# A change to a kernel

A Trainium2 kernel in raw Bass. Each change is traced through the code before it is run; then its result is given, and at the end why.

## The inputs

From the reference program:

~~~python
kernel_name = 'mk_gnn_resnorm_d1_gnn_r8_10d2af'
~~~

The reference program's inputs, by name, type and shape:

~~~text
x: float32 [6250, 256]
src: int32 [206250]
dst: int32 [206250]
edge_attr_16: float32 [206250, 16]
edge_attr_4: float32 [206250, 4]
L0_gnn_W_up0: float32 [64, 64]
L0_gnn_W_up1: float32 [64, 64]
L0_gnn_M1: float32 [16, 64]
L0_gnn_M2: float32 [64, 64]
L0_gnn_M3: float32 [64, 64]
L0_gnn_M4: float32 [64, 256]
L0_gnn_W_lin0: float32 [64, 64]
L0_gnn_W_lin1: float32 [64, 64]
L0_gnn_Wsc0: float32 [64, 64]
L0_gnn_Wsc1: float32 [64, 64]
L0_gnn_Wc0: float32 [64, 5]
L0_gnn_Wc1: float32 [64, 4]
L0_gnn_WB0: float32 [64, 64]
L0_gnn_WB1: float32 [64, 64]
L0_gnn_gamma0: float32 [64]
L0_gnn_beta0: float32 [64]
L0_gnn_gamma1: float32 [64]
~~~

## The kernel

This version passes the check below. Parts that the changes do not touch are left out, as marked.

~~~python
from contextlib import ExitStack
import concourse.bass as bass
from concourse import mybir
P = 128
C = 64
COMP = 4
F = COMP * C
R = 16
N = 6250
E = 206250
G = 4
U = 4
W = 32
SETCOLS = G // 2 * P
PAIRCOLS = 2 * SETCOLS
# ... lines 16 to 21 stand in the diff
CH = 200
CHUNKS = HALF // CH
UPT = 5
XRING = 4
OUTRING = 3
UPCHUNKS = NODES // (UPT * P)
NTILES = HALF // P
RING = 5
# ... lines 30 to 36 stand in the diff
f32 = mybir.dt.float32
f32r = mybir.dt.float32r
i32 = mybir.dt.int32
u32 = mybir.dt.uint32
ALU = mybir.AluOpType
ACT = mybir.ActivationFunctionType
# ... lines 43 to 54 stand in the diff
     (2, 3, 0), (3, 3, 1), (2, 2, 2), (3, 2, 3)),
)
STARTS = SCHEDULE[0][:4]
STOPS = SCHEDULE[1][-4:]
def build(nc, x_pairs, x_sets, src, dst, sh, rbf, w, out):
    up_table = nc.dram_tensor("up_table", (NODES, F), f32, kind="Internal").ap()
    with ExitStack() as whole:
        def sb(name, shape, dt=f32, ctx=whole):
            return ctx.enter_context(nc.sbuf_tensor(name, shape, dt))
        def sem(name):
            return whole.enter_context(nc.semaphore(name))
        wts = sb("wts", [P, 11, P])
        m1d = sb("m1d", [2 * R, P])
        m4 = sb("m4", [P, F])
        wc0 = sb("wc0", [P, 5])
        wc1 = sb("wc1", [P, 4])
        gamma0 = sb("gamma0", [P, 1])
        beta0 = sb("beta0", [P, 1])
        gamma1 = sb("gamma1", [P, 1])
        ident = sb("ident", [P, P])
        pair = sb("pair", [P, P])
        eps = sb("eps", [P, 1])
        fold = sb("fold", [P, W])
        acc = sb("acc", [P, 2, ACCW])
        x_all = sb("x_all", [P, COMP, HALF])
        with ExitStack() as edges:
            src_all = sb("src_all", [P, TILES], u32, edges)
            rel = sb("rel", [P, TILES], f32, edges)
            sh_all = sb("sh_all", [P, TILES, COMP], f32, edges)
            start_row = sb("start_row", [1, GROUPS], i32, edges)
            passes = sb("passes", [1, 1], i32, edges)
            columns = sb("columns", [P, W], f32, edges)
            rbf_first = sb("rbf_first", [2 * R, 2, PAIRCOLS], f32, edges)
            sh_loaded = sem("sh_loaded")
            prepare(nc, w, x_pairs, src, dst, sh, rbf, rbf_first, wts, m1d, m4, wc0, wc1, gamma0, beta0, gamma1, ident, pair,
                    fold, eps, acc, up_table, src_all, rel, sh_all, start_row, passes, columns, sh_loaded, sem)
            edge_phase(nc, edges, rbf, rbf_first, x_sets, x_all, up_table, m1d, m4, wts, fold, acc, src_all, rel, sh_all,
                       start_row, passes, columns, sh_loaded, sem)
        with ExitStack() as nodes:
            node_phase(nc, nodes, x_all, wts, wc0, wc1, gamma0, beta0, gamma1, ident, pair, eps, acc, out, sem)
def prepare(nc, w, x_pairs, src, dst, sh, rbf, rbf_first, wts, m1d, m4, wc0, wc1, gamma0, beta0, gamma1, ident, pair, fold, eps,
            acc, up_table, src_all, rel, sh_all, start_row, passes, columns, sh_loaded, sem):
# ... lines 97 to 107 left out
    moved = sem("up_moved")
# ... lines 109 to 112 left out
    blocks = GROUPS // TBLOCK
    lo, hi = slice(0, C), slice(C, 2 * C)
    LOWEST, SPREAD, HIGHEST = 2, 4, 8
    with ExitStack() as ctx:
        def sb(name, shape, dt=f32):
            return ctx.enter_context(nc.sbuf_tensor(name, shape, dt))
        xin = sb("xin", [P, XRING, 2, UPT * P])
        up_out = sb("up_out", [P, OUTRING, UPT, F])
        dst_i = sb("dst_i", [P, TILES], i32)
        iota_i = sb("iota_i", [P, W], i32)
        low = sb("low", [P, GROUPS])
        low_t = sb("low_t", [TBLOCK, blocks])
        low_b = sb("low_b", [TBLOCK, blocks, P])
        start = sb("start", [P, GROUPS])
# ... lines 127 to 129 left out
        up_ps = ctx.enter_context(nc.psum_tensor("up_ps", [P, 2, UPT + 1, F], f32))
        window_ps = ctx.enter_context(nc.psum_tensor("window_ps", [P, 2, 512], f32))
        rows = up_table.rearrange("(p n) f -> p n f", p=P)
        block = ctx.enter_context(nc.Block())
        @block.sync
        def _(sp):
            def load(c):
                if c >= XRING:
                    sp.wait_ge(product, c - XRING + 1)
                sp.dma_start(xin[:, c % XRING], x_pairs[:, c]).then_inc(x_loaded[c % XRING], 16)
            sp.wait_ge(up_cleared, 1)
            for tile, a, b in ((UP_A, "W_up0", "W_up1"), (UP_B, "W_up1", "W_up1")):
                sp.dma_start(wts[lo, tile, lo], w[a]).then_inc(up_weights, 16)
                sp.dma_start(wts[hi, tile, hi], w[b]).then_inc(up_weights, 16)
            load(0)
            sp.dma_start(dst_i[:, :], dst).then_inc(dst_loaded, 16)
            for c in range(1, UPCHUNKS):
                load(c)
            sp.dma_start(src_all[:, :], src).then_inc(src_loaded, 16)
            for g in range(2):
                sp.dma_start(rbf_first[:, g, :], rbf[g]).then_inc(src_loaded, 16)
            sp.wait_ge(src_loaded, 48)
        @block.tensor
        def _(pe):
            def multiply(c):
                pe.wait_ge(x_loaded[c % XRING], c // XRING * 16 + 16)
                if c >= 2:
                    pe.wait_ge(moved, c - 1)
                for t in range(UPT):
                    nc.tensor.matmul(up_ps[:, c % 2, t, 0:P], xin[:, c % XRING, 0, t * P:(t + 1) * P],
                                     wts[:, UP_A, :], start=True, stop=True)
                    last = nc.tensor.matmul(up_ps[:, c % 2, t, P:2 * P], xin[:, c % XRING, 1, t * P:(t + 1) * P],
                                            wts[:, UP_B, :], start=True, stop=True)
                last.then_inc(product, 1)
# ... lines 164 to 168 left out
            for k in range(blocks):
                last = nc.tensor.transpose(window_ps[0:TBLOCK, 0, k * P:(k + 1) * P],
                                           low[:, k * TBLOCK:(k + 1) * TBLOCK], ident[:, :])
            last.then_inc(transposed, 1)
# ... lines 173 to 175 left out
            for k in range(blocks):
                last = nc.tensor.matmul(window_ps[:, 1, k * TBLOCK:(k + 1) * TBLOCK], low_b[:, k, :],
                                        ident[0:TBLOCK, 0:TBLOCK], start=True, stop=True)
            last.then_inc(transposed, 1)
            for c in range(4, UPCHUNKS):
# ... lines 181 to 184 left out
        def _(act):
            for c in range(UPCHUNKS):
# ... lines 187 to 189 left out
                nc.scalar.activation(up_out[:, c % OUTRING], up_ps[:, c % 2, 0:UPT, :], ACT.Identity).then_inc(moved, 1)
                act.wait_ge(moved, c + 1)
                act.dma_start(rows[:, c * UPT:(c + 1) * UPT, :], up_out[:, c % OUTRING]).then_inc(stored[c % OUTRING], 16)
            act.dma_start(sh_all[:, :, :], sh).then_inc(sh_loaded, 16)
            for b in range(OUTRING):
                act.wait_ge(stored[b], 16 * -(-(UPCHUNKS - b) // OUTRING))
        @block.gpsimd
        def _(pool):
            nc.gpsimd.iota(iota_i[:, :], pattern=[[1, W]], base=0, channel_multiplier=0).then_inc(iota_made, 1)
            nc.gpsimd.memset(ident[:, :], 0.0).then_inc(zeroed, 1)
            nc.gpsimd.memset(pair[:, :], 0.0).then_inc(zeroed, 1)
# ... lines 201 to 209 left out
            for r in range(2):
                put(m1d[r * R:(r + 1) * R, r * C:(r + 1) * C], w["M1"])
            for tile, name in ((M2D, "M2"), (M3D, "M3"), (WB0D, "WB0"), (WB1D, "WB1"), (SC0D, "Wsc0"),
                               (SC1D, "Wsc1")):
                put(wts[lo, tile, lo], w[name])
                put(wts[hi, tile, hi], w[name])
            put(wts[lo, LIN0_LO, lo], w["W_lin0"])
            put(wts[lo, LIN1_LO, lo], w["W_lin1"])
            put(wts[hi, LIN1_HI, lo], w["W_lin1"])
# ... lines 219 to 223 left out
            for n, shift in enumerate((0, C, -C)):
                nc.gpsimd.affine_select(out=pair[:, :], in_=pair[:, :], compare_op=ALU.not_equal, fill=1.0,
                                        base=shift, pattern=[[-1, P]], channel_multiplier=1).then_inc(made, 1)
                pool.wait_ge(made, n + 2)
            for n in range(P // W):
                nc.gpsimd.affine_select(out=fold[:, :], in_=fold[:, :], compare_op=ALU.not_equal, fill=1.0,
                                        base=-W * n, pattern=[[-1, W]], channel_multiplier=1).then_inc(made, 1)
                pool.wait_ge(made, n + 5)
        @block.vector
        def _(dve):
            count = [0]
            def step(ins):
                count[0] += 1
                ins.then_inc(done, 1)
                dve.wait_ge(done, count[0])
            nc.vector.memset(wts[:, UP_A:UP_B + 1, :], 0.0).then_inc(up_cleared, 1)
            nc.vector.memset(wts[:, UP_B + 1:, :], 0.0).then_inc(cleared, 1)
            nc.vector.memset(m1d[:, :], 0.0).then_inc(cleared, 1)
# ... lines 242 to 246 left out
            step(nc.vector.tensor_reduce(low[:, :], rel[:, :].rearrange("p (g t) -> p g t", t=G), X, ALU.min))
            assert count[0] == LOWEST
            dve.wait_ge(transposed, 1)
            step(nc.vector.tensor_reduce(low_t[:, :],
                                         window_ps[0:TBLOCK, 0, :].rearrange("g (k p) -> g k p", p=P), X, ALU.min))
            step(nc.vector.tensor_copy(low_b[:, :, :], low_t[:, :].unsqueeze(2).broadcast_to([TBLOCK, blocks, P])))
            assert count[0] == SPREAD
            nc.vector.memset(acc[:, :, :], 0.0)
            dve.wait_ge(transposed, 2)
            step(nc.vector.tensor_copy(start[:, :], window_ps[:, 1, 0:GROUPS]))
            step(nc.vector.tensor_copy(start_row[:, :], start[0:1, :]))
            rel3 = rel[:, :].rearrange("p (g t) -> p g t", t=G)
            step(nc.vector.tensor_tensor(rel3, rel3, start[:, :].unsqueeze(2).broadcast_to([P, GROUPS, G]),
                                         ALU.subtract))
            step(nc.vector.tensor_reduce(high[:, :], rel[:, :], X, ALU.max))
            assert count[0] == HIGHEST
            dve.wait_ge(weights, 16 * 29)
            nc.vector.tensor_scalar(m4[:, 3 * C:4 * C], m4[:, 3 * C:4 * C], 3.0 ** -0.5, None,
                                    ALU.mult).then_inc(scaled, 1)
            dve.wait_ge(transposed, 3)
            step(nc.vector.tensor_reduce(high_1[:, :], window_ps[0:1, 0, 0:P], X, ALU.max))
            step(nc.vector.tensor_copy(high_i[:, 0:1], high_1[:, :]))
# ... lines 269 to 279 stand in the diff
    xg = sb("xg", [P, U, G, F])
# ... lines 281 to 291 stand in the diff
    gathered = [sem(f"gathered{b}") for b in range(U)]
    idx_staged = sem("idx_staged")
    gather_gate = sem("gather_gate")
    tile_gate = sem("tile_gate")
    x_all_loaded = sem("x_all_loaded")
    mlp_product = sem("mlp_product")
    mlp_active = sem("mlp_active")
    radial_ready = sem("radial_ready")
    columns_made = sem("columns_made")
    onehot_made = sem("onehot_made")
    shot_made = sem("shot_made")
    prod_ready = sem("prod_ready")
    summed = sem("summed")
    moved = sem("moved")
    folded = sem("folded")
    added = sem("added")
    per_pass = [*rbf_loaded, x_all_loaded, idx_staged, gather_gate, tile_gate, mlp_product, mlp_active, radial_ready, columns_made,
                onehot_made, shot_made, prod_ready, summed, moved, folded, added]
    n_passes = nc.values_load(passes[0:1, 0:1], min_val=1, max_val=N // W + 1)
    with nc.Fori(0, n_passes) as k:
        earlier = k * (16 * G * (GROUPS // U))
# ... lines 313 to 415 stand in the diff
                    nc.vector.tensor_tensor(
# ... lines 417 to 428 stand in the diff
                        o[:, :, 0:5:4, :], rad[:, :, 0:2 * C].rearrange("p t (s c) -> p t s c", c=C),
                        rows[:, :, 0:C].unsqueeze(2).broadcast_to([P, G, 2, C]), ALU.mult)
                    nc.vector.tensor_tensor(
                        o[:, :, 1:4, :], rad[:, :, 2 * C:3 * C].unsqueeze(2).broadcast_to([P, G, 3, C]),
                        vector_rows, ALU.mult)
# ... lines 434 to 504 stand in the diff
                            else:
                                o = o.rearrange("n (s c) -> n s c", c=C)[:, 0:harmonic + 1:harmonic, :]
                                terms = terms[:, 4 + harmonic:3:-harmonic, :]
                            last = nc.tensor.matmul(o, shot[:, b, tile, harmonic, :], terms,
# ... lines 509 to 554 stand in the diff
            @block.vector
            def _(dve):
                nc.vector.tensor_scalar(rel[:, :], rel[:, :], float(-W), None, ALU.add)
                nc.vector.tensor_scalar(start_row[:, :], start_row[:, :], float(W), float(N), ALU.add, ALU.min)
def node_phase(nc, ctx, x_all, wts, wc0, wc1, gamma0, beta0, gamma1, ident, pair, eps, acc, out, sem):
    def sb(name, shape, dt=f32):
        return ctx.enter_context(nc.sbuf_tensor(name, shape, dt))
    o_all = sb("o_all", [P, COMP, HALF])
    sums = sb("sums", [P, 2, CHUNKS])
    tot = sb("tot", [P, 4])
    stat = sb("stat", [P, 12])
    dense_phase(nc, wts, wc0, wc1, x_all, o_all, sums, acc, sem)
    norm_scales(nc, gamma0, beta0, gamma1, pair, eps, o_all, sums, tot, stat, sem)
    finish(nc, x_all, o_all, stat, ident, eps, out, sem)
def dense_phase(nc, wts, wc0, wc1, x_all, o_all, sums, acc, sem):
    a_ready = sem("a_ready")
    squares = sem("squares")
    lines = sem("lines")
    poly = sem("poly")
# ... lines 574 to 576 left out
    with ExitStack() as ctx:
        def sb(name, shape):
            return ctx.enter_context(nc.sbuf_tensor(name, shape, f32))
        sq = sb("sq", [P, 2, COMP, CH])
        line = sb("line", [P, 2, 2, CH])
        vv = sb("vv", [P, 2, CH])
        q = sb("q", [P, 2, 2, CH])
        basis = sb("basis", [P, 2, COMP, CH])
        junk = sb("junk", [P, 2, 3, CH])
        a_ps = ctx.enter_context(nc.psum_tensor("a_ps", [P, 2, COMP, 256], f32))
        o_ps = ctx.enter_context(nc.psum_tensor("o_ps", [P, 2, COMP, 256], f32))
        block = ctx.enter_context(nc.Block())
        @block.tensor
        def _(pe):
            def linear(i, b):
                j = i * 2 + b
                if not first(j, 2):
                    pe.wait_ge(b_ready, j - 1)
                for k in range(COMP):
                    wide = (LIN0_LO, LIN1_HI, LIN1_LO, LIN1_HI)[k]
                    for s in range(2):
                        node = j * CH + s * HALF
                        last = nc.tensor.matmul(a_ps[s * C:(s + 1) * C, b, k, 0:CH], wts[:, wide, 0:C],
                                                acc[:, k // 2, node:node + CH], start=True, stop=True)
                last.then_inc(a_ready, 1)
            def outputs(i, b):
                j = i * 2 + b
                if not first(j, 2):
                    pe.wait_ge(o_moved, j - 1)
                pe.wait_ge(b_ready, j + 1)
                for k in range(COMP):
                    nc.tensor.matmul(o_ps[:, b, k, 0:CH], wts[:, SC1D if k else SC0D, :],
                                     x_all[:, k, bass.ds(j * CH, CH)], start=True, stop=False)
                    last = nc.tensor.matmul(o_ps[:, b, k, 0:CH], wts[:, WB1D if k else WB0D, :],
                                            basis[:, b, k, :], start=False, stop=True)
                last.then_inc(o_ready, 1)
            for b in range(2):
                linear(0, b)
            for i in range(CHUNKS // 2):
                for b in range(2):
                    if i < CHUNKS // 2 - 1:
# ... lines 618 to 620 left out
        def _(act):
            def read(i, b):
                j = i * 2 + b
                act.wait_ge(a_ready, j + 1)
                if not first(j, 2):
                    act.wait_ge(b_ready, j - 1)
                nc.scalar.activation(sq[:, b], a_ps[:, b, :, 0:CH], ACT.Square).then_inc(squares, 1)
                for n, wc in enumerate((wc0, wc1)):
                    last = nc.scalar.activation(line[:, b, n, :], a_ps[:, b, 0, 0:CH], ACT.Identity,
                                                bias=wc[:, 0:1], scale=wc[:, 1:2])
                last.then_inc(lines, 1)
            def move(i, b):
                j = i * 2 + b
                act.wait_ge(o_ready, j + 1)
                nc.scalar.activation(o_all[:, 0, bass.ds(j * CH, CH)], o_ps[:, b, 0, 0:CH], ACT.Identity,
                                     accum_out=sums[:, 0, bass.ds(j, 1)])
                nc.scalar.activation(o_all[:, 1:COMP, bass.ds(j * CH, CH)], o_ps[:, b, 1:COMP, 0:CH], ACT.Identity)
                if not first(j, 2):
                    act.wait_ge(o_moved, j - 1)
                nc.scalar.activation(junk[:, b], o_ps[:, b, 1:COMP, 0:CH], ACT.Square,
                                     accum_out=sums[:, 1, bass.ds(j, 1)]).then_inc(o_moved, 1)
            def step(i):
                for b in range(2):
                    read(i, b)
                    move(i - 1, b)
# ... lines 646 to 648 left out
            with act.Fori(2, CHUNKS // 2) as i:
                step(i)
            for b in range(2):
                move(CHUNKS // 2 - 1, b)
        @block.vector
        def _(dve):
            def step(i, b):
                j = i * 2 + b
                dve.wait_ge(squares, j + 1)
                nc.vector.tensor_tensor(vv[:, b], sq[:, b, 1], sq[:, b, 2], ALU.add).then_inc(poly, 1)
                dve.wait_ge(lines, j + 1)
                nc.vector.scalar_tensor_tensor(q[:, b, 0], sq[:, b, 0], wc0[:, 3:4], line[:, b, 0], ALU.mult, ALU.add)
                dve.wait_ge(poly, j * 5 + 1)
                nc.vector.tensor_tensor(vv[:, b], vv[:, b], sq[:, b, 3], ALU.add)
                nc.vector.scalar_tensor_tensor(q[:, b, 1], sq[:, b, 0], wc1[:, 2:3], line[:, b, 1], ALU.mult, ALU.add)\
                  .then_inc(poly, 1)
                dve.wait_ge(poly, j * 5 + 2)
                nc.vector.scalar_tensor_tensor(q[:, b, 0], vv[:, b], wc0[:, 4:5], q[:, b, 0], ALU.mult, ALU.add)\
                  .then_inc(poly, 1)
                nc.vector.scalar_tensor_tensor(q[:, b, 1], vv[:, b], wc1[:, 3:4], q[:, b, 1], ALU.mult, ALU.add)\
                  .then_inc(poly, 1)
                dve.wait_ge(poly, j * 5 + 3)
                nc.vector.tensor_tensor(q[:, b, 0], a_ps[:, b, 0, 0:CH], q[:, b, 0], ALU.mult).then_inc(poly, 1)
                dve.wait_ge(poly, j * 5 + 4)
                if not first(j, 2):
                    dve.wait_ge(o_ready, j - 1)
                nc.vector.tensor_tensor(basis[:, b, 1:COMP, :], a_ps[:, b, 1:COMP, 0:CH],
                                        q[:, b, 1].unsqueeze(1).broadcast_to([P, 3, CH]), ALU.mult)
                dve.wait_ge(poly, j * 5 + 5)
                nc.vector.scalar_tensor_tensor(basis[:, b, 0, :], vv[:, b], wc0[:, 2:3], q[:, b, 0], ALU.mult, ALU.add)\
                  .then_inc(b_ready, 1)
# ... lines 680 to 685 left out
def norm_scales(nc, gamma0, beta0, gamma1, pair, eps, o_all, sums, tot, stat, sem):
# ... lines 687 to 689 left out
    with ExitStack() as ctx:
# ... lines 691 to 695 left out
        def _(dve):
            count = [0]
            def step(ins):
                count[0] += 1
                ins.then_inc(dve_step, 1)
                dve.wait_ge(dve_step, count[0])
# ... lines 702 to 715 left out
        def _(pe):
            pe.wait_ge(dve_step, 2)
            nc.tensor.matmul(ps[:, 0:2], pair[:, :], part[:, 0:2], start=True, stop=True).then_inc(pe_step, 1)
            pe.wait_ge(act_step, 2)
            pe.wait_ge(dve_step, 4)
            nc.tensor.matmul(ps[:, 2:3], pair[:, :], part[:, 2:3], start=True, stop=True).then_inc(pe_step, 1)
# ... lines 722 to 730 left out
def finish(nc, x_all, o_all, stat, ident, eps, out, sem):
# ... lines 732 to 744 left out
    with ExitStack() as ctx:
        y = ctx.enter_context(nc.sbuf_tensor("y", [P, RING, COMP, P], f32))
        st = ctx.enter_context(nc.sbuf_tensor("st", [P, RING, 2, 6], f32))
        mv = ctx.enter_context(nc.sbuf_tensor("mv", [P, RING, 2, 2], f32))
# ... lines 749 to 751 left out
        res = ctx.enter_context(nc.sbuf_tensor("res", [P, RING, 2, F], f32))
        y_ps = ctx.enter_context(nc.psum_tensor("y_ps", [P, RING, 2, F], f32))
        block = ctx.enter_context(nc.Block())
        @block.vector
        def _(dve):
            def vectors(i, b):
# ... lines 758 to 761 left out
                nc.vector.scalar_tensor_tensor(y[:, b, 1:COMP, :], o_all[:, 1:COMP, cols],
                                               stat[:, SCALE1:SCALE1 + 1], x_all[:, 1:COMP, cols],
                                               ALU.mult, ALU.add).then_inc(y1_made, 1)
            def statistics(i, b):
                dve.wait_ge(y_turned, i * RING + b + 1)
                for s in range(2):
                    last = nc.vector.bn_stats(st[:, b, s, :], y_ps[:, b, s, :])
                last.then_inc(ln_stats, 1)
            def moments(i, b):
                dve.wait_ge(ln_stats, i * RING + b + 1)
                dve.sem_inc(ln_gate, 1)
                for s in range(2):
                    last = nc.vector.bn_aggr(mv[:, b, s, :], st[:, b, s, :])
                last.then_inc(ln_moments, 1)
# ... lines 776 to 782 left out
            def step(i, b, ahead=True):
                statistics(i, b)
                if not first(i * RING + b):
                    inverses(*step_at(i, b, -1, RING))
                if ahead:
                    vectors(*step_at(i, b, 2, RING))
                if not first(i * RING + b):
                    shifts(*step_at(i, b, -1, RING))
                moments(i, b)
# ... lines 792 to 803 left out
        def _(pool):
            def scalars(i, b):
                g = i * RING + b
                pool.wait_ge(y0_scaled, g + 1)
                nc.gpsimd.tensor_tensor(y[:, b, 0, :], y[:, b, 0, :], x_all[:, 0, bass.ds(g * P, P)],
                                        ALU.add).then_inc(y0_made, 1)
# ... lines 810 to 815 left out
        def _(act):
# ... lines 817 to 826 left out
            def results(i, b):
# ... lines 828 to 831 left out
                for s in range(2):
                    last = nc.scalar.activation(res[:, b, s, :], y_ps[:, b, s, :], ACT.Identity,
                                                bias=shift[:, b, s:s + 1], scale=rstd[:, b, s:s + 1])
                last.then_inc(res_made, 1)
            def step(i, b, ahead=True):
                if ahead:
                    scale(*step_at(i, b, 3, RING))
                square_root(i, b)
                if not first(i * RING + b):
                    results(*step_at(i, b, -1, RING))
# ... lines 842 to 852 left out
        def _(pe):
            def step(i, b):
                g = i * RING + b
                pe.wait_ge(y0_made, g + 1)
                pe.wait_ge(y1_made, g + 1)
                if not first(g, RING):
                    pe.wait_ge(res_made, g - RING + 1)
                vector = y_ps[:, b, :, C:F].rearrange("p s (c k) -> p k s c", k=3)
                for k in range(COMP):
                    last = nc.tensor.transpose(vector[:, k - 1] if k else y_ps[:, b, :, 0:C], y[:, b, k, :],
                                               ident[:, :])
                last.then_inc(y_turned, 1)
# ... lines 865 to 870 left out
        def _(sp):
            def store(i, b, rows=(P, P)):
                g = i * RING + b
                sp.wait_ge(res_made, g + 1)
# ... lines 875 to 884 left out
            for b in range(RING):
                sp.wait_ge(stored[b], 32 * last_i + (32 if last_i * RING + b <= LAST_FULL else 16))
# ... lines 887 to 920 left out
~~~

## The check

Each version is built for the chip and then run in the instruction-level simulator with its race detector on. The run must end, and the outputs must be finite and agree with the reference within bounds. A version can fail by a data race, a semaphore race, a deadlock, NaN or inf, wrong values, a read of memory that it has not written, or a refusal by the build. The simulator fills memory that was never written with NaN and refuses most reads of bytes that still belong to an earlier tile. The race detector takes semaphore waits and drains, with what follows from them, as order. Queue order serves between TensorE's matmuls and transposes, except in the row-tile case below; on another engine it does not order a compute instruction's write after an earlier compute instruction's read, whatever the distance. It also counts as data races, when nothing orders them, two engines on one PSUM bank and 32-partition quadrant, reads included; two matmuls from different row tiles of one tiling mode into one bank and quadrant; and two Pool instructions in which different Q7 cores both read or both write the same 16 partitions, the cores being counted from each operand's start partition. A wait on an engine's compute instruction covers its earlier compute instructions. Most reads of SBUF or PSUM bytes last written under another tensor's name are refused, padding included.

## Change 1, to the kernel above

~~~diff
--- before.py
+++ after.py
@@ -16,6 +16,8 @@
 GROUPS = -(-E // (U * G * P)) * U
 USED = -(-E // (G * P))
 LAST_I = GROUPS // U - 1
+PAIRS = GROUPS // 2
+AHEAD = 6
 TILES = GROUPS * G
 HALF = -(-N // (2 * P)) * P
 NODES = 2 * HALF
@@ -30,7 +32,7 @@
 ACCW = NODES + W
 EPS = 1e-5
 TBLOCK = 101
-assert USED - LAST_I * U == 3 and HALF % CH == 0 and NTILES % RING == 0 and CHUNKS % 2 == 0 and UPCHUNKS % 2 == 0 and GROUPS % TBLOCK == 0
+assert USED - LAST_I * U == 3 and U == 4 and HALF % CH == 0 and NTILES % RING == 0 and CHUNKS % 2 == 0 and UPCHUNKS % 2 == 0 and GROUPS % TBLOCK == 0
 LAST_FULL = (N - HALF) // P
 LAST_ROWS = N - HALF - LAST_FULL * P
 UP_A, UP_B, M2D, M3D, WB0D, WB1D, SC0D, SC1D, LIN0_LO, LIN1_LO, LIN1_HI = range(11)
@@ -43,12 +45,8 @@
 X = mybir.AxisListType.X
 def first(step, count=1):
     return isinstance(step, int) and step < count
-def following(i, b, count=1):
-    return (i, b + count) if b + count < U else (i + 1, b + count - U)
 def step_at(i, b, d, unroll):
     return i + (b + d) // unroll, (b + d) % unroll
-def preceding(i, b, count=1):
-    return (i, b - count) if b >= count else (i - 1, b - count + U)
 SCHEDULE = (
     ((0, 0, 0), (1, 0, 1), (0, 1, 2), (1, 1, 3), (0, 2, 2), (1, 2, 3), (0, 3, 2), (1, 3, 3)),
     ((2, 0, 0), (3, 0, 1), (2, 1, 2), (3, 1, 3),
@@ -269,11 +267,33 @@
             step(nc.vector.tensor_scalar(high_i[:, 1:2], high_i[:, 0:1], W.bit_length() - 1, None,
                                          ALU.arith_shift_right))
             step(nc.vector.tensor_scalar(passes[:, :], high_i[:, 1:2], 1.0, None, ALU.add))
+FIRST_LAYERS = ((0, 0), (1, 0), (2, 0), (0, 1), (1, 1), (0, 2))
+assert len(FIRST_LAYERS) == AHEAD
+def to_come(w, count):
+    return not isinstance(w, int) or w + count < PAIRS
+def exists(pair, r):
+    return not isinstance(pair, int) or pair * 2 + r < USED
+def layers_before(w):
+    return min(w * 3 + AHEAD, PAIRS * 3 - 1) if isinstance(w, int) else w * 3 + AHEAD
+def bank_of(n, q):
+    return n % 2 if isinstance(n, int) else 3 * q % 2
+def to_be_last(w):
+    return isinstance(w, int) and w == PAIRS - 2
+def last_group(g):
+    return isinstance(g, int) and g == USED - 1
+def run(engine, wave):
+    for w in range(4):
+        wave(*divmod(w, 2))
+    with engine.Fori(2, LAST_I - 1) as i:
+        for q in range(2):
+            wave(i, q)
+    for w in range(PAIRS - 4, PAIRS + 2):
+        wave(*divmod(w, 2))
 def edge_phase(nc, ctx, rbf, rbf_first, x_sets, x_all, up_table, m1d, m4, wts, fold, acc, src_all, rel, sh_all, start_row,
                passes, columns, sh_loaded, sem):
     def sb(name, shape, dt=f32):
         return ctx.enter_context(nc.sbuf_tensor(name, shape, dt))
-    idx = sb("idx", [P, U, G], u32)
+    idx = sb("idx", [P, 2, 2 * G], u32)
     rbf_t = sb("rbf_t", [2 * R, 2, PAIRCOLS])
     hid = sb("hid", [P, 2, PAIRCOLS])
     r3 = sb("r3", [P, 2, PAIRCOLS])
@@ -281,11 +301,11 @@
     prod = sb("prod", [P, 2, G, 8, C])
     shot = sb("shot", [P, U, G, COMP, W])
     quarters = sb("quarters", [P, 2, F])
-    mlp_ps = ctx.enter_context(nc.psum_tensor("mlp_ps", [P, PAIRCOLS], f32))
+    mlp_ps = ctx.enter_context(nc.psum_tensor("mlp_ps", [P, 2, PAIRCOLS], f32))
     radial_ps = ctx.enter_context(nc.psum_tensor("radial_ps", [P, 2, G, F], f32))
-    sum_ps = ctx.enter_context(nc.psum_tensor("sum_ps", [P, 512], f32))
+    sum_ps = ctx.enter_context(nc.psum_tensor("sum_ps", [P, 2, F], f32))
     shared_ps = ctx.enter_context(nc.psum_tensor("shared_ps", [P, 512], f32))
-    folded_ps = shared_ps[:, 0:2 * W].rearrange("p (h w) -> p h w", h=2)
+    folded_ps = shared_ps[:, 0:4 * W].rearrange("p (r h w) -> p r h w", r=2, h=2)
     onehot_ps = shared_ps[:, P:P + G * W].rearrange("p (t w) -> p t w", t=G)
     columns_ps = shared_ps[:, 2 * P:2 * P + W]
     rbf_loaded = [sem(f"rbf_loaded{q}") for q in range(2)]
@@ -313,103 +333,95 @@
         with nc.Block() as block:
             @block.sync
             def _(sp):
-                def load(i, q):
-                    if not first(i, 2):
-                        sp.wait_ge(mlp_product, (i - 1) * 6 + q * 3 + 1)
-                    sp.dma_start(rbf_t[:, q, :], rbf[bass.ds(i * 2 + q, 1), :, :].rearrange("a r c -> r (a c)"))\
-                      .then_inc(rbf_loaded[q], 16)
-                for q in range(2):
-                    load(1, q)
+                def load(p, ring):
+                    if not first(p, 4):
+                        sp.wait_ge(mlp_product, p * 3 - 6)
+                    sp.dma_start(rbf_t[:, ring, :], rbf[bass.ds(p, 1), :, :].rearrange("a r c -> r (a c)"))\
+                      .then_inc(rbf_loaded[ring], 16)
+                def loads(i):
+                    for q in range(2):
+                        load(i * 2 + q, q)
+                loads(1)
                 cuts = [2 + (LAST_I - 1) * k // (COMP + 1) for k in range(COMP + 2)]
                 with sp.Fori(cuts[0], cuts[1]) as i:
-                    for q in range(2):
-                        load(i, q)
+                    loads(i)
                 for k in range(COMP):
                     sp.dma_start(x_all[:, k, :], x_sets[:, k, :]).then_inc(x_all_loaded, 16)
                     with sp.Fori(cuts[k + 1], cuts[k + 2]) as i:
-                        for q in range(2):
-                            load(i, q)
+                        loads(i)
                 sp.wait_ge(x_all_loaded, 16 * COMP)
             @block.scalar
             def _(act):
-                def stage(i, b):
-                    nc.scalar.copy(idx[:, b, :], src_all[:, bass.ds((i * U + b) * G, G)]).then_inc(idx_staged, 1)
-                def restage(i, b):
-                    act.wait_ge(gathered[b], earlier + (i + 1) * (16 * G))
-                    stage(i + 1, b)
-                def hidden(i, q, layer):
-                    act.wait_ge(mlp_product, i * 6 + q * 3 + layer + 1)
-                    o = hid[:, layer] if layer < 2 else r3[:, q]
-                    nc.scalar.activation(o, mlp_ps[:, :], ACT.Silu).then_inc(mlp_active, 1)
-                def move(i, b):
-                    g = i * U + b
-                    act.wait_ge(summed, g + 1)
+                def stage(p, ring):
+                    nc.scalar.copy(idx[:, ring, :], src_all[:, bass.ds(p * (2 * G), 2 * G)]).then_inc(idx_staged, 1)
+                def hidden(n, bank, layer, pair=None, ring=None):
+                    act.wait_ge(mlp_product, n + 1)
+                    if layer == 2 and not first(pair, 2):
+                        act.wait_ge(radial_ready, pair * 2 - 2)
+                    o = hid[:, layer] if layer < 2 else r3[:, ring]
+                    nc.scalar.activation(o, mlp_ps[:, bank, :], ACT.Silu).then_inc(mlp_active, 1)
+                def move(g, ring):
+                    act.wait_ge(summed, g + 1 if ring or last_group(g) else g + 2)
                     if not first(g, 2):
                         act.wait_ge(folded, g - 1)
-                    nc.scalar.activation(quarters[:, b % 2, :], sum_ps[:, 0:F], ACT.Identity)\
-                      .then_inc(moved, 1)
-                def step(i, q, to_hide=True, to_stage=True):
-                    g = i * U + 2 * q
-                    ahead = (i, 1) if q == 0 else (i + 1, 0)
-                    if to_hide:
-                        hidden(*ahead, 0)
-                    if not first(g) and (to_stage or q == 0):
-                        back_i, back_b = preceding(i, 2 * q)
-                        if not (isinstance(back_i, int) and (back_i + 1) * U + back_b >= USED):
-                            restage(back_i, back_b)
-                    if to_hide:
-                        hidden(*ahead, 1)
-                    if not first(g):
-                        move(*preceding(i, 2 * q))
-                    if to_hide:
-                        hidden(*ahead, 2)
-                    if to_stage:
-                        restage(i, 2 * q)
-                    move(i, 2 * q)
-                for b in range(U):
-                    stage(0, b)
-                for layer in range(3):
-                    hidden(0, 0, layer)
-                for q in range(2):
-                    step(0, q)
-                with act.Fori(1, LAST_I) as i:
-                    for q in range(2):
-                        step(i, q)
-                step(LAST_I, 0, to_stage=False)
-                step(LAST_I, 1, to_hide=False, to_stage=False)
+                    nc.scalar.activation(quarters[:, ring, :], sum_ps[:, ring, :], ACT.Identity).then_inc(moved, 1)
+                def wave(i, q):
+                    w = i * 2 + q
+                    n = layers_before(w)
+                    if not first(w, 2):
+                        for r in range(2):
+                            if exists(w - 2, r):
+                                move((w - 2) * 2 + r, r)
+                    if to_come(w, 1):
+                        hidden(n, bank_of(n, q), 2, w + 1, (q + 1) % 2)
+                    if to_come(w, 2):
+                        hidden(n + 1, (3 * q + 1) % 2, 1)
+                    if not first(w) and to_come(w, 1):
+                        for r in range(2):
+                            act.wait_ge(gathered[(2 * q - 2 + r) % U],
+                                        earlier + ((i + 1) if q else i) * (16 * G))
+                        stage(w + 1, (q + 1) % 2)
+                    if to_come(w, 3):
+                        hidden(n + 2, 3 * q % 2, 0)
+                for p in range(2):
+                    stage(p, p)
+                for n, (layer, pair) in enumerate(FIRST_LAYERS):
+                    hidden(n, n % 2, layer, pair, pair % 2)
+                run(act, wave)
             @block.gpsimd
             def _(pool):
-                def gather(b):
-                    for t in range(G):
-                        nc.gpsimd.indirect_dma_start(
-                            out=xg[:, b, t, :], out_offset=None, in_=up_table[:, :],
-                            in_offset=bass.IndirectOffsetOnAxis(ap=idx[:, b, t:t + 1], axis=0))\
-                          .then_inc(gathered[b], 16)
-                def regather(i, b):
-                    pool.wait_ge(prod_ready, i * U + b - U + 1)
-                    pool.wait_ge(idx_staged, i * U + b + 1)
+                def gather(p, q):
+                    if not first(p, 2):
+                        pool.wait_ge(prod_ready, p * 2 - 2)
+                    if not first(p, 2):
+                        pool.wait_ge(summed, p * 2 - 2)
+                    pool.wait_ge(idx_staged, p + 1)
                     pool.sem_inc(gather_gate, 1)
-                    gather(b)
-                for b in range(U):
-                    pool.wait_ge(idx_staged, b + 1)
-                    gather(b)
+                    for r in range(2):
+                        if exists(p, r):
+                            for t in range(G):
+                                nc.gpsimd.indirect_dma_start(
+                                    out=xg[:, 2 * q + r, t, :], out_offset=None, in_=up_table[:, :],
+                                    in_offset=bass.IndirectOffsetOnAxis(
+                                        ap=idx[:, q, r * G + t:r * G + t + 1], axis=0))\
+                                  .then_inc(gathered[2 * q + r], 16)
+                for q in range(2):
+                    gather(q, q)
                 with pool.Fori(1, LAST_I) as i:
-                    for b in range(U):
-                        regather(i, b)
-                for b in range(USED - LAST_I * U):
-                    regather(LAST_I, b)
+                    for q in range(2):
+                        gather(i * 2 + q, q)
+                for q in range(2):
+                    gather(LAST_I * 2 + q, q)
             @block.vector
             def _(dve):
-                def onehots(i, b):
-                    g = i * U + b
+                def onehots(g):
                     if not first(g):
                         dve.wait_ge(shot_made, g)
                     nc.vector.tensor_tensor(
                         onehot_ps, columns_ps.unsqueeze(1).broadcast_to([P, G, W]),
                         rel[:, bass.ds(g * G, G)].unsqueeze(2).broadcast_to([P, G, W]), ALU.is_equal)\
                       .then_inc(onehot_made, 1)
-                def harmonics(i, b):
-                    g = i * U + b
+                def harmonics(g, b):
                     dve.wait_ge(onehot_made, g + 1)
                     if not first(g, U):
                         dve.wait_ge(summed, g - U + 1)
@@ -417,12 +429,11 @@
                         shot[:, b, :, :, :], onehot_ps.unsqueeze(2).broadcast_to([P, G, COMP, W]),
                         sh_all[:, bass.ds(g * G, G), :].unsqueeze(3).broadcast_to([P, G, COMP, W]), ALU.mult)\
                       .then_inc(shot_made, 1)
-                def products(i, b):
-                    g = i * U + b
+                def products(g, b, round):
                     if not first(g, 2):
                         dve.wait_ge(summed, g - 1)
                     dve.wait_ge(radial_ready, g + 1)
-                    dve.wait_ge(gathered[b], earlier + (i + 1) * (16 * G))
+                    dve.wait_ge(gathered[b], earlier + round * (16 * G))
                     rad, rows, o = radial_ps[:, b % 2], xg[:, b], prod[:, b % 2]
                     vector_rows = rows[:, :, C:F].rearrange("p t (s c) -> p t s c", c=C)
                     nc.vector.tensor_tensor(
@@ -434,71 +445,67 @@
                     nc.vector.tensor_tensor(
                         o[:, :, 5:8, :], rad[:, :, 3 * C:F].unsqueeze(2).broadcast_to([P, G, 3, C]),
                         vector_rows, ALU.mult).then_inc(prod_ready, 1)
-                def add(i, b):
-                    g = i * U + b
+                def add(g, ring):
                     start = dve.value_load(start_row[0:1, bass.ds(g, 1)], min_val=0, max_val=N)
-                    dve.wait_ge(folded, g + 1)
+                    dve.wait_ge(folded, g + 1 if ring or last_group(g) else g + 2)
                     if not first(g):
                         dve.wait_ge(added, g)
                     window = acc[:, :, bass.ds(start, W)]
-                    nc.vector.tensor_tensor(window, folded_ps, window, ALU.add).then_inc(added, 1)
-                def step(i, b, ahead=True):
-                    if not first(i * U + b, 2):
-                        add(*preceding(i, b, 2))
-                    if ahead:
-                        onehots(*following(i, b))
-                        harmonics(*following(i, b))
-                    products(i, b)
+                    nc.vector.tensor_tensor(window, folded_ps[:, ring], window, ALU.add).then_inc(added, 1)
+                def wave(i, q):
+                    w = i * 2 + q
+                    for r in range(2):
+                        if not first(w) and exists(w - 1, r):
+                            products(w * 2 - 2 + r, (2 * q - 2 + r) % U, (i + 1) if q else i)
+                    for r in range(2):
+                        if not first(w, 2) and exists(w - 2, r):
+                            add((w - 2) * 2 + r, r)
+                    for r in range(2):
+                        if exists(w, r):
+                            onehots(w * 2 + r)
+                            harmonics(w * 2 + r, 2 * q + r)
                 nc.vector.tensor_copy(columns_ps, columns[:, :]).then_inc(columns_made, 1)
                 dve.wait_ge(sh_loaded, 16)
                 dve.wait_ge(columns_made, 1)
-                onehots(0, 0)
-                harmonics(0, 0)
-                for b in range(U):
-                    step(0, b)
-                with dve.Fori(1, LAST_I) as i:
-                    for b in range(U):
-                        step(i, b)
-                for b in range(USED - LAST_I * U):
-                    step(LAST_I, b, ahead=LAST_I * U + b + 1 < USED)
-                for g in range(USED - 2, USED):
-                    add(LAST_I, g - LAST_I * U)
+                run(dve, wave)
             @block.tensor
             def _(pe):
                 lo, hi = slice(0, C), slice(C, 2 * C)
                 halves = (lo, hi)
-                def layer(i, q, n):
-                    if n == 0:
-                        if not first(i):
-                            pe.wait_ge(rbf_loaded[q], i * 16)
-                        if not (first(i) and q == 0):
-                            pe.wait_ge(mlp_active, i * 6 + q * 3)
-                        pe.sem_inc(tile_gate, 1)
-                        data = (rbf_first if first(i) else rbf_t)[:, q, :]
-                        last = nc.tensor.matmul(mlp_ps[:, :], m1d[:, :], data, start=True, stop=True)
-                    else:
-                        pe.wait_ge(mlp_active, i * 6 + q * 3 + n)
-                        last = nc.tensor.matmul(mlp_ps[:, :], wts[:, M2D + n - 1, :], hid[:, n - 1, :], start=True, stop=True)
-                    last.then_inc(mlp_product, 1)
-                def radial(i, b):
-                    g = i * U + b
-                    q, r = divmod(b, 2)
-                    pe.wait_ge(mlp_active, i * 6 + q * 3 + 3)
+                def first_layer(n, bank, pair, ring, round):
+                    if not first(pair, 2):
+                        pe.wait_ge(rbf_loaded[ring], round * 16)
+                    if not first(n, 2):
+                        pe.wait_ge(mlp_active, n - 1)
+                    pe.sem_inc(tile_gate, 1)
+                    data = (rbf_first if first(pair, 2) else rbf_t)[:, ring, :]
+                    nc.tensor.matmul(mlp_ps[:, bank, :], m1d[:, :], data, start=True, stop=True).then_inc(mlp_product, 1)
+                def later_layer(n, bank, layer, active):
+                    pe.wait_ge(mlp_active, active)
+                    nc.tensor.matmul(mlp_ps[:, bank, :], wts[:, M2D + layer - 1, :], hid[:, layer - 1, :],
+                                     start=True, stop=True).then_inc(mlp_product, 1)
+                def radial(w, q, r):
+                    g = w * 2 + r
+                    if r == 0:
+                        pe.wait_ge(mlp_active, FIRST_LAYERS.index((2, 0)) + 1 if first(w) else layers_before(w - 1) + 1)
                     if not first(g, 2):
                         pe.wait_ge(prod_ready, g - 1)
                     pe.sem_inc(tile_gate, 1)
                     for n in range(2):
                         for c in range(2):
-                            last = nc.tensor.matmul(radial_ps[:, b % 2, 2 * c + n, :],
+                            last = nc.tensor.matmul(radial_ps[:, r, 2 * c + n, :],
                                                     r3[halves[c], q, r * SETCOLS + n * P:r * SETCOLS + (n + 1) * P], m4[halves[c], :],
                                                     start=True, stop=True)
                     last.then_inc(radial_ready, 1)
-                def segment_sum(i, b):
-                    g = i * U + b
+                def segment_sum(g, b):
                     pe.wait_ge(prod_ready, g + 1)
+                    if not first(g, 2):
+                        pe.wait_ge(moved, g - 1 if b % 2 else g)
+                    pe.wait_ge(shot_made, g + 1)
+                    pe.sem_inc(tile_gate, 1)
                     for part in range(2):
                         for tile, harmonic, quarter in SCHEDULE[part]:
-                            o = sum_ps[quarter * W:(quarter + 1) * W, 0:F]
+                            o = sum_ps[quarter * W:(quarter + 1) * W, b % 2, :]
                             terms = prod[:, b % 2, tile]
                             if harmonic == 0:
                                 terms = terms[:, 0:4, :]
@@ -509,46 +516,38 @@
                                                     start=(tile, harmonic, quarter) in STARTS,
                                                     stop=(tile, harmonic, quarter) in STOPS, skip_group_check=True)
                     last.then_inc(summed, 1)
-                def folding(i, b):
-                    g = i * U + b
+                def folding(g, ring):
                     pe.wait_ge(moved, g + 1)
-                    if isinstance(g, int) and g + 2 >= USED:
+                    pe.wait_ge(shot_made, min(g + 4 - ring, USED) if isinstance(g, int) else g + 4 - ring)
+                    if last_group(g):
                         pe.wait_ge(added, g)
-                    else:
-                        pe.wait_ge(shot_made, g + 3)
                     for h in range(2):
-                        last = nc.tensor.matmul(folded_ps[:, h, :], quarters[:, b % 2, h * P:(h + 1) * P],
+                        last = nc.tensor.matmul(folded_ps[:, ring, h, :], quarters[:, ring, h * P:(h + 1) * P],
                                                 fold[:, :], start=True, stop=True)
                     last.then_inc(folded, 1)
-                def step(i, q, ahead=True, odd=True):
-                    b = 2 * q
-                    g = i * U + b
-                    next_pair = (i, 1) if q == 0 else (i + 1, 0)
-                    if ahead:
-                        layer(*next_pair, 0)
-                    radial(i, b)
-                    if ahead:
-                        layer(*next_pair, 1)
-                    if not first(g):
-                        folding(*preceding(i, b, 2))
-                        segment_sum(*preceding(i, b))
-                    if ahead:
-                        layer(*next_pair, 2)
-                    if odd:
-                        radial(i, b + 1)
-                    if not first(g):
-                        folding(*preceding(i, b))
-                    segment_sum(i, b)
-                for n in range(3):
-                    layer(0, 0, n)
-                for q in range(2):
-                    step(0, q)
-                with pe.Fori(1, LAST_I) as i:
-                    for q in range(2):
-                        step(i, q)
-                step(LAST_I, 0)
-                step(LAST_I, 1, ahead=False, odd=False)
-                folding(LAST_I, 2)
+                def wave(i, q):
+                    w = i * 2 + q
+                    n = layers_before(w)
+                    if to_come(w, 1):
+                        later_layer(n, bank_of(n, q), 2, n if to_be_last(w) else n - 1)
+                    if to_come(w, 2):
+                        later_layer(n + 1, (3 * q + 1) % 2, 1, n)
+                    for r in range(2):
+                        if not first(w, 2) and exists(w - 2, r):
+                            folding((w - 2) * 2 + r, r)
+                    if to_come(w, 3):
+                        first_layer(n + 2, 3 * q % 2, w + 3, (q + 1) % 2, i + 1 + q)
+                    for r in range(2):
+                        if not first(w) and exists(w - 1, r):
+                            segment_sum(w * 2 - 2 + r, (2 * q - 2 + r) % U)
+                        if exists(w, r):
+                            radial(w, q, r)
+                for n, (layer, pair) in enumerate(FIRST_LAYERS):
+                    if layer == 0:
+                        first_layer(n, n % 2, pair, pair % 2, pair // 2)
+                    else:
+                        later_layer(n, n % 2, layer, n)
+                run(pe, wave)
         for s in [*per_pass]:
             nc.gpsimd.sem_clear(s)
         with nc.Block() as block:
~~~

### Trace

1. Hunks in order.
 - Constants: `PAIRS`, `AHEAD`, and `U == 4` asserted. `following` and `preceding` are dropped.
 - New helpers: `FIRST_LAYERS`, `layers_before`, `bank_of`, `run`.
 - `idx` becomes [P,2,8]. `mlp_ps` becomes two banks. `sum_ps` becomes [P,2,F]. `folded_ps` gets two rings.
 - SP: `load(p, ring)` with a new product count.
 - ACT: `wave` with move, three hiddens and stage.
 - Pool: gathers by pair, with an added `summed` wait.
 - DVE: products, adds and onehots by pair.
 - PE: layers, folding, sums and radials by wave.

2. Constants. GROUPS = 404, USED = 403, LAST_I = 100, PAIRS = 202. `run` issues waves 0..3, then i = 2..98 (waves 4..197), then 198..203, so none is skipped or doubled. The prologue has 6 layers, waves 0..198 three each (597), wave 199 two, wave 200 one: 606 = 3*202. `layers_before` gives 603 at wave 199 and 605 at wave 200, which matches.

3. Space. PSUM: `mlp_ps` 2 banks, `radial_ps` 2*4*256*4 = 8 KiB = 4 banks, `sum_ps` 1, `shared_ps` 1. That makes exactly 8. `idx` keeps its size, so SBUF does not grow. Each mlp matmul has N = 512, one bank.

4. Does an MLP layer read `hid` too early or overwrite a bank being read? In wave w, n = 3w+6. Layer 2 of pair w+1 needs layer 1 from index n-2 and waits `mlp_active` n-1, which also frees its bank. Layer 1 of pair w+2 needs index n-1 and waits n. Layer 0 waits n+1, which frees the bank of n. At wave 200, n = 605 and the producer is index 604, so the count must be 605; `n if to_be_last(w) else n - 1` gives it. The banks on both engines agree: 3q%2 equals n%2 for n = 3w+6, and 605 uses `n % 2` = 1 on both. ACT overwrites `hid[0]` after product n+3, behind its reader n+1, and `hid[1]` after n+2, behind reader n. Closed.

5. `r3` ring: the write for pair p waits `radial_ready` 2p-2, so both radials of pair p-2 are done. Radial w waits `layers_before(w-1)+1`: 3 at w = 0 by the index of (2,0), 9-2 = 7 at w = 1 (pair 1's layer 2 is index 6), 606 at w = 201. All match.

6. `rbf_t`: pair p waits product 3p-6. The reader is layer 0 of pair p-2, index 3p-7: for p = 4 index 5, for p = 5 index 8, for p = 201 index 596. Its completion is precisely the awaited count. The read side waits rounds: wave 198 reads pair 201 with i = 99, q = 0, round 100, and ring 1 gets pairs 3..201, 100 loads. The next load of a ring follows PE's wait on the previous one, so no two loads share a count.

7. Gathers. Pair p waits `prod_ready` 2p-2, covering the readers of the same `xg` slots, and `idx_staged` p+1. Stage w+1 waits both slots of pair w-1: q = 1 gives slots 0,1 round i+1; q = 0 gives slots 2,3 round i. Pair 201 is staged in wave 200 after pair 199's gathers (rounds 100). The last products: 399 uses slot 3 round 100; 402 uses slot 2 round 101. Slot 3 receives only 100 rounds in the pass, while `earlier` counts 101; the old tail also gave slot 3 one round less, so a second pass had that arithmetic already, and the change leaves its counts the same. The first pass needs nothing from it.

8. Suspicion: both rings of `sum_ps` are 1 KiB, so they share one bank. Can ACT read ring 0 while PE writes ring 1? `act.wait_ge(summed, g + 1 if ring or last_group(g) else g + 2)` holds the even move until both sums are done. The next even sum waits `moved` g, so both earlier moves are finished; the odd one sits behind it in PE order. Group 402 waits 403 and nothing follows. The Trainium skill's PSUM page says `first_mm` clears the bits of the whole bank on the quadrants the matmul writes, not the data; ring 0's accumulation is already finished when ring 1's start comes, so its values stay. Quarters 2 and 3 start with two column blocks and the later ones overwrite or add as before. No conflict.

9. Suspicion: `shared_ps` holds folds, onehots and columns in one bank. PE wave v folds pair v-2 after `shot_made` 2v, that is after onehots of pair v-1 and, by DVE completion, the adds of pair v-3. DVE then touches the bank only in the add of pair v-2, waiting for `folded` 2v-2, both folds; onehots of pair v follow. First: v = 2 waits 4 shots, and DVE stops at add(0) for 2 folds. End: wave 202 waits min(404,403) = 403; adds 400 and 401 wait 402 folds; fold 402 waits `added` 402; add 402 waits 403. The bank is never shared in time.

10. Other rings. `prod` is rewritten after `summed` g-1, `shot[b]` after `summed` g-3, `quarters` after `folded` g-1, `radial_ps[r]` after `prod_ready` g-1. `onehot_ps` is rewritten after `shot_made` g, and `acc` windows after `added` g. Radial's two row halves keep separate banks (c picks the bank). The K = 32 first layer reuses a bank only after ACT has read it.

11. Cycles? PE wave w needs ACT's move (summed in PE wave w-1) and DVE wave w-1. DVE wave w-1 needs PE folds of pair w-3, which are in PE wave w-1. DVE wave w products need radials from PE wave w-1, and PE wave w sums need those products. Gather of pair w-1 needs products and sums of pair w-3, from DVE and PE waves w-2. ACT's first hiddens need only PE layers that precede folding; its stage needs gathers of pair w-1, older work; layer 0 needs `mlp_active` n+1, given before the stage. Wave 0 and waves 201..203 run without any missing partner. Every edge points backward.

12. Weighing. No fault is found. The riskiest new access is ACT reading `sum_ps[:, 0]` in the bank PE shares for ring 1, closed by the `g + 2` wait and `moved` g. The forecast is a clean run; residual doubt lies in the unprinted lines and the builder's handling of registers.

Verdict before the run: it passes the check (chance of passing: 85 in 100).

### Result

The version passed the check. It also gave the right result on a Trainium2 chip.

## Why change 1 passed

A near version deadlocked:

~~~text
DeadlockException: Deadlock detected!
simulate(): machine quiescent with 5 timeline(s) still parked — deadlock:
  Core 0: PE waits for DVE, DVE waits for PE.
  The program has branches, so an instruction said to be still to come may never run.
  Core 0: PE is stuck at I-2279 (EventSemaphore, just before kernel.py:527): shot_made (Sem137) is 402 and must be >= 403. DVE I-1002 (TensorTensor, kernel.py:428) adds 1 on each pass of its loop, and DVE is stuck in that loop at I-1553; 18 more instructions would add to it.
[cut]
~~~

From that version to this one:

~~~diff
--- before.py
+++ after.py
@@ -519,9 +519,7 @@
                 def folding(g, ring):
                     pe.wait_ge(moved, g + 1)
-                    if isinstance(g, int) and g + 4 >= USED:
-                        pe.wait_ge(shot_made, USED)
-                        pe.wait_ge(added, g - ring)
-                    else:
-                        pe.wait_ge(shot_made, g + 4 - ring)
+                    pe.wait_ge(shot_made, min(g + 4 - ring, USED) if isinstance(g, int) else g + 4 - ring)
+                    if last_group(g):
+                        pe.wait_ge(added, g)
                     for h in range(2):
                         last = nc.tensor.matmul(folded_ps[:, ring, h, :], quarters[:, ring, h * P:(h + 1) * P],
~~~

The tightest place is the tail of `folding`. `shared_ps` holds the folds and the onehots in one bank, so PE must fold only while DVE is quiet there, yet must not wait for onehots that DVE issues after an add that needs this very fold.

Pair 199 (groups 398, 399) is folded in PE wave 201. The passing line gives `min(g + 4 - ring, USED)`: 402 for group 398 and min(402, 403) = 402 for group 399. DVE reaches 402 in its wave 200, with the onehots and harmonics of groups 400 and 401. It then parks in wave 201 at `add(398)`, which waits `folded` 400, before `onehots(402)`. Both folds proceed.

The near version took its special branch from `g + 4 >= USED`, so from group 399. It required `shot_made` 403, which only group 402's harmonics give, behind that add. That is the cycle in the message: `shot_made` 402, needed 403. The parked `add(398)` is inferred from the code; of DVE the message says only that it waits for PE and is stuck at I-1553.

Group 402 keeps its own guard, `added` 402, so its fold follows DVE's last earlier use of the bank. The rule is from the code: a wait must not name an increment that lies behind the waiter's own result. The chip run was right.

The trace in hindsight. Step 9 decided it: `shot_made` 2v, which is 402 at v = 201, with DVE stopped at an add for two folds. It worked v = 2, 202 and 203 by hand, not 201, the wave where the near version stopped; the general formula covers it. Step 11's "waves 201..203 run without any missing partner" is asserted, thinly shown. Step 12 named the `sum_ps` bank as riskiest; that is a real risk and step 8 closes it. Step 11 is wrong in one word: ACT's first hiddens do not need "only PE layers", since layer 2 of pair w+1 also waits `radial_ready` 2w (the wait of step 5). Those radials are issued by PE wave w-1, so the edge still points backward and the conclusion stands. Step 7's doubt stays open: slot 3 gets 100 rounds while `earlier` adds 101, in both kernels; no printed run shows a second pass (not run as far as shown). The result settles the doubt about register handling in the builder.

To carry over. When a software pipeline is re-cut into waves, work out each clamped or last-group semaphore wait for every tail wave separately, and check that the engine giving the awaited increment is not parked earlier on the waiter's own result.
